# A change to a kernel

A Trainium2 kernel in raw Bass. Each change is traced through the code before it is run; then its result is given, and at the end why.

## The inputs

The reference program's inputs, by name, type and shape:

~~~text
x: float32 [4, 2048, 512]
ctx_1024: float32 [4, 77, 512]
mask_Bx1x1xS2_ik0: int32 [4, 1, 1, 77]
g_xattn: float32 [1]
g_ffn: float32 [1]
L0_xattn_Wq: float32 [512, 512]
L0_xattn_Wk: float32 [512, 512]
L0_xattn_Wv: float32 [512, 512]
L0_xattn_Wo: float32 [512, 512]
L0_ffn_w_gate: float32 [2048, 512]
L0_ffn_w_up: float32 [2048, 512]
L0_ffn_w_down: float32 [512, 2048]
~~~

## The kernel

This version passes the check below. Parts that the changes do not touch are left out, as marked.

~~~python
import concourse.bass as bass
from concourse import mybir
from contextlib import ExitStack
B, S, DM = 4, 2048, 512
NK = 77
NH, DH = 16, 32
FF = 2048
P = 128
GT = 512
TT = GT // P
NG = B * S // GT
GPB = S // GT
KC = DM // P
HC = P // DH
SROWS = HC * NK
PJ = 3
PR = -(-SROWS // PJ)
SW = (PJ - 1) * PR + P
VC = P + HC
FN = FF // GT
FK = FF // P
MAGIC = 1.5 * 2.0 ** 23
EPS = 1e-5
QSHIFT = 2.0 ** -9
TOP = 2.0 ** 14
TENSOR_ORDER = """
    A:q00 F:xq00 A:q10 F:xq10 F:gu00 A:q20 F:gu01 A:q30 F:gu02 A:s00 A:s01 F:gu03 F:xq20 A:s10 A:s11 F:xq30 F:gu10
    A:s20 A:s21 F:gu11 A:s30 A:s31 F:gu12 F:gu13 A:mT00 F:hT00 A:sc00 A:sc01 F:down00 A:sc02 F:gu20 A:sc10 A:pv00
    A:sc11 A:pv01 F:gu21 A:sc12 A:aT00 F:gu22 A:sc20 A:pv10 A:sc21 A:pv11 F:gu23 A:sc22 A:aT10 F:hT10 F:down10
    A:sc30 A:pv20 A:sc31 A:pv21 F:gu30 A:sc32 A:aT20 F:gu31 A:pv30 F:gu32 A:pv31 N:xT00 F:gu33 N:xT10 A:aT30 F:hT20
    N:xT20 F:down20 N:xT30 A:wo00 F:hT30 A:wo10 F:down30 A:wo20 A:wo30
"""
SCALAR_ORDER = """
    A:q00 F:xq00 A:q10 F:xq10 F:gu00 A:q20 F:gu01 A:q30 F:gu02 F:gu03 F:xq20 F:xq30 F:gu10 F:hq00 F:gu11 F:gu12
    F:gu13 F:hT00 F:hq10 A:sc00 A:sc01 A:sc02 F:gu20 A:sc10 A:sc11 F:gu21 A:sc12 A:aT00 F:gu22 A:sc20 A:sc21 F:gu23
    A:sc22 A:aT10 F:hT10 F:hq20 A:sc30 A:sc31 F:gu30 A:sc32 A:aT20 F:gu31 F:gu32 N:xT00 F:gu33 N:xT10 A:aT30 F:hT20
    F:hq30 N:xT20 N:xT30 F:hT30 A:zq00 A:zq10 A:zq20 A:zq30
"""
VECTOR_ORDER = """
    A:q00 A:q10 F:gu00 F:hm00 A:q20 F:gu01 F:hm01 A:q30 F:gu02 F:hm02 A:s00 A:s01 F:gu03 F:hm03 F:hs00 A:s10 A:s11
    F:gu10 F:hm10 A:s20 A:s21 F:gu11 F:hm11 A:s30 A:s31 F:gu12 F:hm12 A:mh00 F:gu13 F:hm13 F:hs10 A:mT00 A:sc00
    A:sc01 F:down00 A:sc02 F:gu20 F:hm20 A:sc10 A:pv00 A:sc11 A:pv01 F:gu21 F:hm21 A:sc12 A:aT00 F:gu22 F:hm22
    A:sc20 A:pv10 A:sc21 A:pv11 F:gu23 F:hm23 F:hs20 A:sc22 A:aT10 F:down10 A:sc30 A:pv20 A:sc31 A:pv21 N:ln00
    F:gu30 F:hm30 A:sc32 A:aT20 F:gu31 F:hm31 N:xn00 A:pv30 F:gu32 F:hm32 A:pv31 N:xT00 N:xn10 F:gu33 F:hm33 F:hs30
    N:xT10 N:xn20 A:aT30 N:xT20 N:xn30 F:down20 N:xT30 A:wo00 A:st00 A:zn00 A:za00 A:wo10 A:st10 F:down30 A:wo20
    A:st20 A:zn10 A:za10 A:wo30 A:st30 A:zn20 A:za20 A:zn30 A:za30
"""
TENSOR_FIRST = """
    A:q00 A:q10 A:q20 A:q30 A:s00 A:s01 A:s10 A:s11 A:s20 A:s21 A:s30 A:s31 A:mT00 A:sc00 A:sc01 A:sc02 A:sc10
    A:pv00 A:sc11 A:pv01 A:sc12 A:aT00 A:sc20 A:pv10 A:sc21 A:pv11 A:sc22 A:aT10 A:sc30 A:pv20 A:sc31 A:pv21 A:sc32
# ... lines 51 to 66 stand in the diff
    return [(w[0], w[2:-2], int(w[-2]), int(w[-1])) for w in order.split() if w[0] in parts]
def gated_cross_attention_and_ternary_ffn(nc, x, ctx4, mask_keys, mask_cols, mask_rows, gates, wqT, wkT, wvT, woT,
                                          wgT, wuT, wdT, ident_c, sel_c, tmask_c, bmask_c, out):
    f32, f16, bf16 = mybir.dt.float32, mybir.dt.float16, mybir.dt.bfloat16
    f8, i32, i16 = mybir.dt.float8e4, mybir.dt.int32, mybir.dt.int16
    ALU, ACT, AX = mybir.AluOpType, mybir.ActivationFunctionType, mybir.AxisListType
    RADD, RMAX = bass.bass_isa.ReduceOp.add, bass.bass_isa.ReduceOp.max
    x_v = x.rearrange("b s d -> (b s) d").rearrange("(g t p) d -> g p t d", t=TT, p=P)
    out_v = out.rearrange("b s d -> (b s) d").rearrange("(g t p) d -> g p t d", t=TT, p=P)
    ctx = ExitStack()
    with ctx:
        def sb(name, shape, dt):
            return ctx.enter_context(nc.sbuf_tensor(name, shape, dt))
        def sem(name):
            return ctx.enter_context(nc.semaphore(name))
        wq_hi, wq_lo = sb("wq_hi", [P, KC, DM], f16), sb("wq_lo", [P, KC, DM], f16)
        wo_hi, wo_lo = sb("wo_hi", [P, KC, DM], f16), sb("wo_lo", [P, KC, DM], f16)
        k_hi, k_lo = sb("k_hi", [P, B, KC, SW], f16), sb("k_lo", [P, B, KC, SW], f16)
        v_hi = sb("v_hi", [PR, B, KC, PJ, VC], f16)
        v_lo = sb("v_lo", [PR, B, KC, PJ, P], f16)
        tern = [sb(n, [P, 4 * FF], f8) for n in ("tern_gate", "tern_up", "tern_down")]
# ... lines 88 to 91 left out
        con = sb("con", [P, 40], f32)
        xbig = sb("xbig", [P, 3 * TT * DM], f32)
        xs = xbig[:, 0:2 * TT * DM].rearrange("p (u t d) -> p u t d", u=2, t=TT)
# ... lines 95 to 102 left out
        work = sb("work", [P, 5120], f32)
        p32 = work[:, 0:PJ * GT].rearrange("p (j n) -> p j n", j=PJ)
        p_hi = work[:, 1536:3072].bitcast(f16).rearrange("p (u j n) -> p u j n", u=2, j=PJ)
        p_lo = work[:, 3072:4608].bitcast(f16).rearrange("p (u j n) -> p u j n", u=2, j=PJ)
# ... lines 107 to 113 left out
        region = sb("region", [P, 4 * FF], f32)
        h = region[:, 0:2 * FF].rearrange("p (u n) -> p u n", u=2)
        hT = region[:, 2 * FF:3 * FF].bitcast(bf16).rearrange("p (u k n) -> p u k n", u=2, k=FK)
        o2 = sb("o2", [P, 2, DM], f32)
        xqT = region[:, 3 * FF:3 * FF + 1024].bitcast(bf16).rearrange("p (k n) -> p k n", k=KC)
        z = region[:, 3 * FF + 1024:].rearrange("p (u d) -> p u d", u=2)
        st1, mv1, rs1 = sb("st1", [P, TT, 6], f32), sb("mv1", [P, TT, 2], f32), sb("rs1", [P, 4, TT], f32)
        st2, mv2, rs2 = sb("st2", [P, TT, 6], f32), sb("mv2", [P, TT, 2], f32), sb("rs2", [P, TT, 4], f32)
        pace = sb("pace", [P, 1], f32)
        rcp = sb("rcp", [P, 2, 2, HC], f32)
        fs = sb("fs", [P, TT, 16], f32)
        AMAX, AQ, SQ, AQ2, CG, KAP, HMX, HCL, HAQ, HRC, HSC, HOUT = range(12)
        hmx = sb("hmx", [P, 2, FN], f32)
# ... lines 127 to 134 stand in the diff
        k_mm, v_mm, v_masked, v_split, v_blocks = (sem(n) for n in ("k_mm", "v_mm", "v_masked", "v_split", "v_blocks"))
# ... lines 136 to 142 stand in the diff
            sem(n) for n in ("ln1_stats", "ln1_rstd", "xn_ready", "xT_mm", "xT_hi_ready", "xT_lo_ready"))
        q_mm, q_hi_ready, q_lo_ready, s_mm, smax_ready, mhl_ready, mT_mm, mT_ready = (
            sem(n) for n in ("q_mm", "q_hi_ready", "q_lo_ready", "s_mm", "smax_ready", "mhl_ready", "mT_mm", "mT_ready"))
        st_mm, exp_ready, p_hi_ready, p_lo_ready, pv_mm, sum_rcp, norm_ready = (
            sem(n) for n in ("st_mm", "exp_ready", "p_hi_ready", "p_lo_ready", "pv_mm", "sum_rcp", "norm_ready"))
        aT_mm, aT_hi_ready, aT_lo_ready, wo_mm, x2_ready = (
            sem(n) for n in ("aT_mm", "aT_hi_ready", "aT_lo_ready", "wo_mm", "x2_ready"))
        ln2_stats, ln2_rstd, ln2_amax, ln2_scale, ffn_scalars, z_ready, z_norm, xqT_mm, xqT_ready = (
            sem(n) for n in ("ln2_stats", "ln2_rstd", "ln2_amax", "ln2_scale", "ffn_scalars", "z_ready", "z_norm",
                             "xqT_mm", "xqT_ready"))
        gate_mm, up_mm, z_scale, tanh_ready, silu_ready, hmul_ready, hmax_ready, hscale_ready, hq_ready, hT_mm, hT_ready = (
            sem(n) for n in ("gate_mm", "up_mm", "z_scale", "tanh_ready", "silu_ready", "hmul_ready", "hmax_ready", "hscale_ready",
                             "hq_ready", "hT_mm", "hT_ready"))
        down_mm, out_ready = sem("down_mm"), sem("out_ready")
        (GX, GF, WQM, WOM, KM, VM, S_WQ, S_WO, S_K, S_V, I_WQ, I_WO, I_K, I_V, ESC, YSC, M_G, M_U, M_D, R_G, R_U, R_D,
         CG0, KAP0, OUT0, ACC) = range(26)
        def c(i, n=1, rows=P):
            return con[0:rows, i:i + n]
        wk32, wv32, wq32, wo32 = (region[:, i * FF:(i + 1) * FF].rearrange("p (k n) -> p k n", k=KC) for i in range(4))
        ctx32 = work[:, 0:KC * B * NK].rearrange("p (k b n) -> p k b n", k=KC, b=B)
        kt32 = q32[:, 0:KC * B * NK].rearrange("p (c b n) -> p c b n", c=KC, b=B)
        v32 = aT[0:NK, :].rearrange("p (b n) -> p b n", b=B)
        vhi_t = work[0:NK, 0:1024].bitcast(f16).rearrange("p (b n) -> p b n", b=B)
        vlo_t = work[0:NK, 1024:2048].bitcast(f16).rearrange("p (b n) -> p b n", b=B)
        vhi_p = work[0:PR, 2048:5120].bitcast(f16).rearrange("p (j b n) -> p j b n", j=PJ, b=B)
        vlo_p = xbig[0:PR, 3072:6144].bitcast(f16).rearrange("p (j b n) -> p j b n", j=PJ, b=B)
        a_flat = at32[:, :, :, :].rearrange("p u t n -> p (u t n)")
        mi_cols = a_flat[:, 0:B * NK].bitcast(i32)
# ... lines 171 to 173 left out
        ksum, kn = nmax[:, 0, :].rearrange("p (c b) -> p c b", c=KC), nmax[:, 1, 0:B]
        kfix = aT[:, 0:KC * B * NK].rearrange("p (c b n) -> p c b n", c=KC, b=B)
        mi_keys, w_keys = nmax[0:NK, 1, 4:8].bitcast(i32), nmax[0:NK, 1, 8:12]
        none_kept = nmax[:, 1, 12:16]
        mi_rows, w_rows = nmax[0:PR, 2, 0:12].bitcast(i32), nmax[0:PR, 3, 0:12]
        bmask = sb("bmask", [PR, PJ, VC], f32)
        segments = []
        r = 0
        while r < SROWS:
            n = min(NK - r % NK, PR - r % PR)
            segments.append((r // PR, r % PR, r % NK, n))
            r += n
        ln1_sums, rstd_step, dve_loop, dve_quant, dve_ffn, ln2_halves, hout_ready = (
            sem(n) for n in ("ln1_sums", "rstd_step", "dve_loop", "dve_quant", "dve_ffn", "ln2_halves", "hout_ready"))
# ... lines 188 to 196 left out
        def _(sp):
            sp.dma_start(wk32, wkT.rearrange("(k p) n -> p k n", p=P)).then_inc(wk_in, 16)
            sp.dma_start(ctx32, ctx4.rearrange("(k p) b n -> p k b n", p=P)).then_inc(ctx_in, 16)
            for dst, src in ((ident[:, :], ident_c), (tmask[:, :], tmask_c), (bmask[:, :, :], bmask_c),
                             (mi_cols, mask_cols), (mi_keys, mask_keys), (mi_rows, mask_rows), (c(GX, 2), gates), (sel32, sel_c)):
                sp.dma_start(dst, src).then_inc(consts_in, 16)
            sp.dma_start(wv32, wvT.rearrange("(k p) n -> p k n", p=P)).then_inc(wv_in, 16)
            sp.dma_start(wq32, wqT.rearrange("(k p) n -> p k n", p=P)).then_inc(wq_in, 16)
            sp.dma_start(wo32, woT.rearrange("(k p) n -> p k n", p=P)).then_inc(wq_in, 16)
            for u in range(2):
                sp.sem_inc(out_free[u], 16)
# ... lines 208 to 236 stand in the diff
                    sp.dma_start(out_v[bass.ds(g, 1), :, t, :].rearrange("g p d -> (g p) d"), o2[:, t % 2, :]).then_inc(out_free[t % 2], 16)
            with sp.Fori(0, NG - 2) as g:
                sp.wait_ge(x2_ready, g * TT + TT)
                sp.wait_ge(x_in, g * 16 + 32)
                sp.dma_start(xs[:, bass.ds(g % 2, 1), :, :].rearrange("p u t d -> p (u t) d"),
                             x_v[bass.ds(g + 2, 1)].rearrange("g p t d -> (g p) t d")).then_inc(x_in, 16)
                store(g)
            with sp.Fori(NG - 2, NG) as g:
                store(g)
            for u in range(2):
                sp.wait_ge(out_free[u], 16 + 16 * NG * TT // 2)
        @block.gpsimd
        def _(pool):
            n_step = [0]
            def link(ins):
                n_step[0] += 1
                ins.then_inc(pool_step, 1)
                pool.wait_ge(pool_step, n_step[0])
            for b_ in (k_hi, k_lo):
                nc.gpsimd.memset(b_[:, :, :, :], 0.0).then_inc(cast_ready, 1)
            for i, value in enumerate((EPS, -0.5, 1.5)):
                nc.gpsimd.memset(lnc[:, i, :], value).then_inc(cast_ready, 1)
            pool.wait_ge(wmax_ready, 2)
            nc.gpsimd.partition_all_reduce(c(WQM, 2), c(WQM, 2), P, RMAX).then_inc(wmax_all, 1)
            pool.wait_ge(kmax_ready, 1)
            nc.gpsimd.partition_all_reduce(c(KM), c(KM), P, RMAX).then_inc(kmax_all, 1)
            def newton(ve, y, t1, t2, var, steps, last):
# ... lines 264 to 267 left out
                eps, neg_half, three_halves = (lnc[:, i, 0:n] for i in range(3))
                step(nc.gpsimd.tensor_tensor(ve, var, eps, ALU.add), 1)
                step(nc.gpsimd.tensor_tensor(y, ve, neg_half, ALU.pow), 2)
                step(nc.gpsimd.tensor_tensor(t1, y, y, ALU.mult), 3)
                step(nc.gpsimd.tensor_tensor(t2, t1, ve, ALU.mult), 4)
# ... lines 273 to 278 stand in the diff
            def ln2(g, before):
                for t in range(TT):
                    done = before + 7 * t
                    pool.wait_ge(ln2_stats, g * TT + (t + 1))
                    newton(*(rs2[:, t, i:i + 1] for i in range(4)), mv2[:, t, 1:2], done, ln2_rstd)
                    aq, cg, kap, sq = (fs[:, t, i:i + 1] for i in (AQ, CG, KAP, AQ2))
                    pool.wait_ge(ln2_scale, g * TT + (t + 1))
                    nc.gpsimd.tensor_tensor(cg, aq, c(CG0), ALU.mult).then_inc(ffn_scalars, 1)
# ... lines 287 to 306 stand in the diff
                ln2(g, g * RS + 12)
            ln2(NG - 1, (NG - 1) * RS + 6)
        @block.scalar
        def _(act):
            n_step = [0]
            def link(ins):
                n_step[0] += 1
                ins.then_inc(act_step, 1)
                act.wait_ge(act_step, n_step[0])
            act.wait_ge(consts_in, 16 * 8)
            link(nc.scalar.activation(c(GX, 2), c(GX, 2), ACT.Tanh))
            nc.scalar.activation(ident16[:, :], ident[:, :], ACT.Copy).then_inc(gate_tanh, 1)
            nc.scalar.activation(sel[:, :, :], sel32, ACT.Copy).then_inc(gate_tanh, 1)
            act.wait_ge(w_scaled, 1)
            nc.scalar.activation(wq_hi[:, :, :], wq32, ACT.Copy, scale=c(S_WQ)).then_inc(w_hi_ready, 1)
            nc.scalar.activation(wo_hi[:, :, :], wo32, ACT.Copy, scale=c(S_WO)).then_inc(w_hi_ready, 1)
            act.wait_ge(cast_ready, 2 + 3)
            act.wait_ge(k_scaled, 1)
            for hh in range(HC):
                rows = slice(hh * DH, (hh + 1) * DH)
# ... lines 327 to 339 stand in the diff
                                     saturate=False).then_inc(tern_ready, 1)
            def xT(g, t, _):
                act.wait_ge(xT_mm, g * TT + (t + 1))
                nc.scalar.activation(xT_hi[:, :, t * P:(t + 1) * P], pb[XBANK[t]][:, :].rearrange("p (c n) -> p c n", c=KC),
                                     ACT.Copy).then_inc(xT_hi_ready, 1)
            def q(g, cc, _):
                act.wait_ge(q_mm, g * KC + (cc + 1))
                nc.scalar.activation(q_hi[:, cc, :], pb[4 + cc][:, :], ACT.Copy, scale=QSHIFT).then_inc(q_hi_ready, 1)
            def sc(g, cc, j):
                k = g * (KC * PJ) + (cc * PJ + j + 1)
                act.wait_ge(st_mm, k)
                if cc:
# ... lines 352 to 358 stand in the diff
                nc.scalar.activation(p_hi[0:PR, cc % 2, j, :], pb[5 + j][0:PR, :], ACT.Exp, scale=c(ESC, rows=PR)).then_inc(p_hi_ready, 1)
            def a_high(g, cc, _):
                act.wait_ge(aT_mm, g * KC + (cc + 1))
                nc.scalar.activation(aT_hi[:, cc, :], pb[4][:, :], ACT.Copy).then_inc(aT_hi_ready, 1)
            def z_quant(g, t, _):
                act.wait_ge(z_scale, g * TT + (t + 1))
                nc.scalar.activation(z[:, t % 2, :], z[:, t % 2, :], ACT.Copy, bias=MAGIC,
                                     scale=fs[:, t, SQ:SQ + 1]).then_inc(z_ready, 1)
            def xq(f, t, _):
                act.wait_ge(xqT_mm, f * TT + (t + 1))
                nc.scalar.activation(xqT[:, :, t * P:(t + 1) * P],
                                     pb[3 - t % 2][:, 0:DM // 2].bitcast(i16).rearrange("p (c n) -> p c n", c=KC),
                                     ACT.Copy).then_inc(xqT_ready, 1)
            def gu(f, t, n):
# ... lines 373 to 377 left out
                nc.scalar.activation(h[:, t % 2, n * GT:(n + 1) * GT], pb[2 * (n % 2)][:, :], ACT.Tanh,
                                     scale=fs[:, t, CG:CG + 1]).then_inc(tanh_ready, 1)
            def hq(f, t, _):
                act.wait_ge(hscale_ready, f * TT + (t + 1))
                nc.scalar.activation(h[:, t % 2, :], h[:, t % 2, :], ACT.Copy, bias=MAGIC,
                                     scale=fs[:, t, HSC:HSC + 1]).then_inc(hq_ready, 1)
            def h_transposed(f, t, _):
                for half in range(2):
                    act.wait_ge(hT_mm, f * (TT * 2) + (2 * t + half + 1))
                    if half == 0 and t >= 2:
                        act.wait_ge(down_mm, f * TT + (t - 1))
                    nc.scalar.activation(hT[:, t % 2, 8 * half:8 * half + 8, :],
                                         pb[half][:, :].bitcast(i16).rearrange("p (c n) -> p c n", c=8),
# ... lines 391 to 403 stand in the diff
            turn(SCALAR_ORDER, "AF", NG - 1, f=NG - 2)
            turn(SCALAR_ORDER, "F", None, f=NG - 1)
        @block.vector
        def _(dve):
            n_step = [0]
            V = nc.vector
            def link(ins):
                n_step[0] += 1
                ins.then_inc(dve_step, 1)
                dve.wait_ge(dve_step, n_step[0])
            def power_scale(mx, s, inv, ready):
                link(V.tensor_scalar(mx, mx, 1e-20, None, ALU.max))
                link(V.tensor_scalar(mx.bitcast(i32), mx.bitcast(i32), 0x7F800000, None, ALU.bitwise_and))
                link(V.reciprocal(s, mx))
                link(V.tensor_scalar(s, s, TOP, None, ALU.mult))
                link(V.tensor_scalar(inv, mx, 1.0 / TOP, None, ALU.mult))
                V.memset(pace[:, :], 0.0).then_inc(ready, 1)
            dve.sem_inc(out_ready, 1)
            link(V.memset(con[:, 2:], 0.0))
            dve.wait_ge(consts_in, 16 * 8)
            link(V.tensor_scalar(keep_cols, mi_cols, 0, None, ALU.not_equal))
            link(V.tensor_scalar(drop_cols, keep_cols, -1.0, 1.0, ALU.mult, ALU.add))
            link(V.tensor_reduce(kn, keep_cols.rearrange("p (b n) -> p b n", b=B), AX.X, ALU.add))
            link(V.tensor_scalar(none_kept, kn, 0.0, None, ALU.is_equal))
            link(V.tensor_scalar(kn, kn, 1.0, None, ALU.max))
            link(V.reciprocal(kn, kn))
            link(V.tensor_scalar(w_keys, mi_keys, 0, None, ALU.not_equal))
            link(V.tensor_tensor(w_keys, w_keys, none_kept[0:NK, :], ALU.add))
            link(V.tensor_scalar(w_rows, mi_rows, 0, None, ALU.not_equal))
            link(V.tensor_tensor(w_rows.rearrange("p (j b) -> p j b", j=PJ), w_rows.rearrange("p (j b) -> p j b", j=PJ),
                                 none_kept[0:PR, :].unsqueeze(1).to_broadcast([PR, PJ, B]), ALU.add))
            dve.wait_ge(wq_in, 32)
            V.tensor_reduce(c(WQM), wq32, AX.XY, ALU.max, apply_absolute_value=True).then_inc(wmax_ready, 1)
            V.tensor_reduce(c(WOM), wo32, AX.XY, ALU.max, apply_absolute_value=True).then_inc(wmax_ready, 1)
            dve.wait_ge(wmax_all, 1)
            power_scale(c(WQM, 2), c(S_WQ, 2), c(I_WQ, 2), w_scaled)
            keep4 = keep_cols.rearrange("p (b n) -> p b n", b=B)
            drop4 = drop_cols.rearrange("p (b n) -> p b n", b=B)
            for cc in range(KC):
                dve.wait_ge(k_mm, cc + 1)
                src = pb[cc][:, 0:B * NK].rearrange("p (b n) -> p b n", b=B)
                ins = V.tensor_tensor(kt32[:, cc], src, keep4, ALU.mult)
            link(ins)
            link(V.tensor_reduce(ksum, kt32, AX.X, ALU.add))
            link(V.tensor_tensor(ksum, ksum, kn.unsqueeze(1).to_broadcast([P, KC, B]), ALU.mult))
            for cc in range(KC):
                ins = V.tensor_tensor(kfix[:, cc], drop4, ksum[:, cc, :].unsqueeze(2).to_broadcast([P, B, NK]), ALU.mult)
            link(ins)
# ... lines 452 to 460 stand in the diff
                dve.wait_ge(v_mm, b + 1)
# ... lines 462 to 477 stand in the diff
            def qstep(ins, n):
                ins.then_inc(dve_quant, 1)
                dve.wait_ge(dve_quant, n)
            def fstep(ins, n):
                ins.then_inc(dve_ffn, 1)
                dve.wait_ge(dve_ffn, n)
            def x_tile(g, t):
                return xs[:, bass.ds(g % 2, 1), t, :].rearrange("p u d -> p (u d)")
            def weight_mean(_, i, __):
                dve.wait_ge(wsum_quarter, 4 * (i + 1))
                V.tensor_reduce(c(M_G + i), c(ACC + 4 * i, 4), AX.X, ALU.add).then_inc(wsum_ready, 1)
# ... lines 489 to 502 stand in the diff
                    ins = V.bn_stats(st1[:, t, :], x_tile(g, t))
                ins.then_inc(ln1_sums, 1)
                dve.wait_ge(ln1_sums, g + 1)
                V.memset(pace[:, :], 0.0)
                for t in range(TT):
                    ins = V.bn_aggr(mv1[:, t, :], st1[:, t, :])
                ins.then_inc(ln1_stats, 1)
            def norm_tile(g, t, _):
# ... lines 511 to 514 left out
                V.tensor_scalar(xn[:, t % 2, :], x_tile(g, t), mv1[:, t, 0:1], rs1[:, 1, t:t + 1],
                                ALU.subtract, ALU.mult).then_inc(xn_ready, 1)
            def xT_low(g, t, _):
                dve.wait_ge(xT_hi_ready, g * TT + (t + 1))
                V.tensor_tensor(xT_lo[:, :, t * P:(t + 1) * P], pb[XBANK[t]][:, :].rearrange("p (c n) -> p c n", c=KC),
                                xT_hi[:, :, t * P:(t + 1) * P], ALU.subtract).then_inc(xT_lo_ready, 1)
            def q_low(g, cc, _):
                dve.wait_ge(q_hi_ready, g * KC + (cc + 1))
                V.scalar_tensor_tensor(q_lo[:, cc, :], pb[4 + cc][:, :], QSHIFT, q_hi[:, cc, :],
                                       ALU.mult, ALU.subtract).then_inc(q_lo_ready, 1)
            def s_max(g, t, half):
                for cc in (2 * half, 2 * half + 1):
                    dve.wait_ge(s_mm, g * (TT * KC) + (t * KC + cc + 1))
                    V.tensor_reduce(nmax[:, t, HC * cc:HC * (cc + 1)],
                                    pb[4 + cc][:, 0:SROWS].rearrange("p (h n) -> p h n", h=HC), AX.X, ALU.max,
                                    negate=True).then_inc(smax_ready, 1)
            def m_split(g, _, __):
                dve.wait_ge(smax_ready, g * (TT * KC) + TT * KC)
                step(V.tensor_copy(mhl[:, :, 0, :], nmax[:, :, :]), g * DS + 1)
                V.tensor_tensor(mhl[:, :, 1, :], nmax[:, :, :], mhl[:, :, 0, :], ALU.subtract).then_inc(mhl_ready, 1)
            def m_blocks(g, _, __):
                dve.wait_ge(mT_mm, g + 1)
                V.tensor_tensor(mT[:, :, :], pb[4][:, 0:64].bitcast(bf16).unsqueeze(1).to_broadcast([P, TT, P]),
                                tmask[:, :].unsqueeze(2).to_broadcast([P, TT, P]), ALU.mult).then_inc(mT_ready, 1)
            def p_low(g, cc, j):
                k = g * (KC * PJ) + (cc * PJ + j + 1)
                dve.wait_ge(exp_ready, k)
                dve.wait_ge(p_hi_ready, k)
                V.tensor_tensor(p_lo[0:PR, cc % 2, j, :], p32[0:PR, j, :], p_hi[0:PR, cc % 2, j, :],
                                ALU.subtract).then_inc(p_lo_ready, 1)
            def normalise(g, cc, hf):
                dve.wait_ge(pv_mm, g * (KC * 2) + (cc * 2 + hf + 1))
                src = pb[4][:, 0:2 * VC].rearrange("p (t n) -> p t n", t=2)
                step(V.reciprocal(rcp[:, hf, :, :], src[:, :, P:VC]), g * DS + (2 + 2 * cc + hf))
                V.tensor_tensor(at32[:, cc % 2, 2 * hf:2 * hf + 2, :].rearrange("p t (h d) -> p t h d", h=HC),
                                src[:, :, 0:P].rearrange("p t (h d) -> p t h d", h=HC),
                                rcp[:, hf, :, :].unsqueeze(3).to_broadcast([P, 2, HC, DH]), ALU.mult).then_inc(norm_ready, 1)
            def a_low(g, cc, _):
                dve.wait_ge(aT_hi_ready, g * KC + cc + 1)
                V.tensor_tensor(aT_lo[:, cc, :], pb[4][:, :], aT_hi[:, cc, :], ALU.subtract).then_inc(aT_lo_ready, 1)
            def residual(g, t, _):
# ... lines 556 to 558 left out
                V.scalar_tensor_tensor(x2[:, t, :], pb[4 + t][:, :], c(YSC), x_tile(g, t), ALU.mult, ALU.add).then_inc(x2_ready, 1)
            def ln2_tile(g, t, _):
# ... lines 561 to 565 left out
            def z_norm_tile(g, t, _):
                if first(g) and t == 0:
                    dve.wait_ge(tern_ready, 12)
# ... lines 569 to 571 left out
                V.tensor_scalar(z[:, t % 2, :], x2[:, t, :], mv2[:, t, 0:1], rs2[:, t, 1:2], ALU.subtract, ALU.mult).then_inc(z_norm, 1)
            def z_amax(g, t, _):
# ... lines 574 to 579 left out
            def gu(f, t, n):
# ... lines 581 to 583 left out
                V.scalar_tensor_tensor(ht, ht, 1.0, pb[2 * (n % 2)][:, :], ALU.add, ALU.mult).then_inc(silu_ready, 1)
# ... lines 585 to 591 left out
            def h_scale(f, t, _):
# ... lines 593 to 602 left out
            def output(f, t, _):
                dve.wait_ge(hout_ready, f * TT + (t + 1))
                dve.wait_ge(down_mm, f * TT + (t + 1))
                dve.wait_ge(out_free[t % 2], f * (16 * TT // 2) + 16 * (t // 2 + 1))
                V.scalar_tensor_tensor(o2[:, t % 2, :], pb[2][:, :], fs[:, t, HOUT:HOUT + 1], x2[:, t, :],
                                       ALU.mult, ALU.add).then_inc(out_ready, 1)
            pieces = {"A": {"q": q_low, "s": s_max, "mh": m_split, "mT": m_blocks, "sc": p_low, "pv": normalise, "aT": a_low,
# ... lines 610 to 638 stand in the diff
            turn(VECTOR_ORDER, "AF", NG - 1, f=NG - 2)
            turn(VECTOR_ORDER, "F", None, f=NG - 1)
        @block.tensor
        def _(pe):
            T = nc.tensor
            def mm3(dst, a_hi_, a_lo_, b_hi_, b_lo_, first, last):
                T.matmul(dst, a_hi_, b_hi_, start=first, stop=False)
                T.matmul(dst, a_hi_, b_lo_, start=False, stop=False)
                return T.matmul(dst, a_lo_, b_hi_, start=False, stop=last)
            pe.wait_ge(wk_in, 16)
            pe.wait_ge(ctx_in, 16)
            for cc in range(KC):
                for k in range(KC):
                    ins = T.matmul(pb[cc][:, 0:B * NK].rearrange("p (b n) -> p b n", b=B), wk32[:, k, cc * P:(cc + 1) * P],
                                   ctx32[:, k, :, 0:NK], start=(k == 0), stop=(k == KC - 1))
                ins.then_inc(k_mm, 1)
            pe.wait_ge(wv_in, 16)
            for b in range(B):
                for k in range(KC):
                    ins = T.matmul(pb[4 + b][0:NK, :], ctx32[:, k, b, 0:NK], wv32[:, k, :], start=(k == 0), stop=(k == KC - 1))
# ... lines 659 to 661 left out
            def keys(which, g, cc, lo, n):
                return which[:, batch_of(g), cc, lo:lo + n].rearrange("p b n -> p (b n)")
            def vals(which, g, cc, j):
                return which[:, batch_of(g), cc, j, :].rearrange("p b n -> p (b n)")
            def xT(g, t, _):
# ... lines 667 to 669 left out
                elif not first(g):
                    pe.wait_ge(p_hi_ready, (g - 1) * (KC * PJ) + ((KC - 1) * PJ + t + 1))
# ... lines 672 to 674 left out
            def q(g, cc, _):
# ... lines 676 to 679 left out
                for k in range(KC):
                    cols = slice(cc * P, (cc + 1) * P)
                    ins = mm3(pb[4 + cc][:, :], wq_hi[:, k, cols], wq_lo[:, k, cols], xT_hi[:, k, :], xT_lo[:, k, :], k == 0, k == KC - 1)
                ins.then_inc(q_mm, 1)
            def s(g, t, half):
                for cc in (2 * half, 2 * half + 1):
# ... lines 686 to 689 left out
                    T.matmul(pb[4 + cc][:, 0:SROWS], q_hi[:, cc, t * P:(t + 1) * P], keys(k_hi, g, cc, 0, SROWS),
                             start=True, stop=True).then_inc(s_mm, 1)
            def m_transpose(g, _, __):
                pe.wait_ge(mhl_ready, g + 1)
                T.transpose(pb[4][:, 0:64].bitcast(bf16), mhl[:, :, :, :].rearrange("p t u h -> p (t u h)"), ident16[:, :]).then_inc(mT_mm, 1)
            def scores(g, cc, j):
                if cc:
                    pe.wait_ge(p_hi_ready, g * (KC * PJ) + (cc * PJ + j + 1 - PJ))
                elif j == 0:
                    pe.wait_ge(mT_ready, g + 1)
                dst = pb[5 + j][:, :]
                mm3(dst, keys(k_hi, g, cc, j * PR, P), keys(k_lo, g, cc, j * PR, P), q_hi[:, cc, :], q_lo[:, cc, :], True, False)
                T.matmul(dst, sel[:, cc, j * PR:j * PR + P], mT[:, :, :].rearrange("p t n -> p (t n)"),
                         start=False, stop=True).then_inc(st_mm, 1)
# ... lines 704 to 710 stand in the diff
                else:
                    pe.wait_ge(norm_ready, g * (KC * 2) + (cc * 2 + 1))
                for t in (2 * hf, 2 * hf + 1):
                    o = (t % 2) * VC
                    tok = slice(t * P, (t + 1) * P)
                    for j in range(PJ):
                        hi = p_hi[0:PR, cc % 2, j, tok]
                        T.matmul(pb[4][:, o:o + VC], hi, vals(v_hi, g, cc, j), start=(j == 0), stop=False)
                        T.matmul(pb[4][:, o:o + P], hi, vals(v_lo, g, cc, j), start=False, stop=False)
                        ins = T.matmul(pb[4][:, o:o + VC], p_lo[0:PR, cc % 2, j, tok], vals(v_hi, g, cc, j), start=False, stop=(j == PJ - 1))
                ins.then_inc(pv_mm, 1)
            def attn_transpose(g, cc, _):
# ... lines 723 to 726 left out
            def wo(g, t, _):
                if t == 0:
                    pe.wait_ge(aT_lo_ready, g * KC + KC)
                elif t == 1:
                    pe.wait_ge(xT_lo_ready, last_x(g))
                    pe.wait_ge(p_hi_ready, g * (KC * PJ) + KC * PJ)
                tok = slice(t * P, (t + 1) * P)
                for cc in range(KC):
                    ins = mm3(pb[4 + t][:, :], aT_hi[:, cc, tok], aT_lo[:, cc, tok], wo_hi[:, cc, :], wo_lo[:, cc, :], cc == 0, cc == KC - 1)
# ... lines 736 to 738 left out
            def xq(f, t, _):
# ... lines 740 to 747 left out
            def gu(f, t, n):
                tok = slice(t * P, (t + 1) * P)
# ... lines 750 to 760 left out
                for w in range(2):
                    for k in range(KC):
                        ins = T.matmul(pb[2 * (n % 2) + w][:, :], xqT[:, k, tok],
                                       tern[w][:, k * FF + n * GT:k * FF + (n + 1) * GT], start=(k == 0), stop=(k == KC - 1))
                    ins.then_inc((gate_mm, up_mm)[w], 1)
            def h_transpose(f, t, _):
# ... lines 767 to 769 left out
                for half in range(2):
                    for k in range(8):
                        lo = (8 * half + k) * P
                        ins = T.transpose(pb[half][:, k * P // 2:(k + 1) * P // 2].bitcast(bf16), low_words(h[:, t % 2, lo:lo + P]), ident16[:, :])
# ... lines 774 to 786 left out
            def turn(order, parts, g, n=None, f=None):
                for part, name, a, b in steps(order, parts):
                    pieces[part][name]({"A": g, "N": n, "F": f, "W": None}[part], a, b)
            pe.wait_ge(v_masked, B)
            turn(TENSOR_ORDER, "N", None, n=0)
            pe.wait_ge(q_weights, 2)
            pe.wait_ge(k_blocks, 1)
# ... lines 794 to 798 left out
def _constants():
    import numpy as np
    sel = np.zeros((P, KC, SW), np.float32)
    bmask = np.zeros((PR, PJ, VC), np.float32)
    for row in range(SROWS):
# ... lines 804 to 809 left out
    return np.eye(P, dtype=np.float32), sel, tmask, bmask
def kernel(x, ctx_1024, mask_Bx1x1xS2_ik0, g_xattn, g_ffn, L0_xattn_Wq, L0_xattn_Wk, L0_xattn_Wv, L0_xattn_Wo,
# ... lines 812 to 820 left out
    rows = np.concatenate([heads, np.zeros((B, PR * PJ - SROWS), mask.dtype)], 1)
    ctxT = np.asarray(ctx_1024).transpose(2, 0, 1)
    ident, sel, tmask, bmask = _constants()
# ... lines 824 to 845 left out
~~~

## The check

Each version is built for the chip and then run in the instruction-level simulator with its race detector on. The run must end, and the outputs must be finite and agree with the reference within bounds. A version can fail by a data race, a semaphore race, a deadlock, NaN or inf, wrong values, a read of memory that it has not written, or a refusal by the build. The simulator fills memory that was never written with NaN and refuses most reads of bytes that still belong to an earlier tile. The race detector takes semaphore waits and drains, with what follows from them, as order. Queue order serves between TensorE's matmuls and transposes, except in the row-tile case below; on another engine it does not order a compute instruction's write after an earlier compute instruction's read, whatever the distance. It also counts as data races, when nothing orders them, two engines on one PSUM bank and 32-partition quadrant, reads included; two matmuls from different row tiles of one tiling mode into one bank and quadrant; and two Pool instructions in which different Q7 cores both read or both write the same 16 partitions, the cores being counted from each operand's start partition. A wait on an engine's compute instruction covers its earlier compute instructions. Most reads of SBUF or PSUM bytes last written under another tensor's name are refused, padding included.

## Change 1, to the kernel above

~~~diff
--- before.py
+++ after.py
@@ -51,16 +51,17 @@
     A:aT20 A:pv30 A:pv31 N:xT00 N:xT10 A:aT30 N:xT20 N:xT30 A:wo00 A:wo10 A:wo20 A:wo30
 """
 SCALAR_FIRST = """
-    A:q00 A:q10 A:q20 A:q30 W:ws00 W:ws01 W:ws02 W:ws03 W:wr00 W:wr01 W:wr02 W:wr03 W:wt00 W:wt01 W:wt02 W:wt03
-    A:sc00 A:sc01 A:sc02 A:sc10 A:sc11 A:sc12 A:aT00 A:sc20 A:sc21 A:sc22 A:aT10 A:sc30 A:sc31 A:sc32 A:aT20 N:xT00
-    N:xT10 A:aT30 N:xT20 N:xT30 W:ws10 W:ws11 W:ws12 W:ws13 W:wr10 W:wr11 W:wr12 W:wr13 W:wt10 W:wt11 W:wt12 W:wt13
-    W:ws20 W:ws21 W:ws22 W:ws23 W:wr20 W:wr21 W:wr22 W:wr23 W:wt20 W:wt21 W:wt22 W:wt23 A:zq00 A:zq10 A:zq20 A:zq30
+    A:q00 A:q10 A:q20 A:q30 W:ws00 W:ws01 W:ws02 W:ws03 W:wt00 W:wt01 W:wt02 W:wt03 A:sc00 A:sc01 A:sc02 A:sc10
+    A:sc11 A:sc12 A:aT00 A:sc20 A:sc21 A:sc22 A:aT10 A:sc30 A:sc31 A:sc32 A:aT20 N:xT00 N:xT10 A:aT30 N:xT20 N:xT30
+    W:ws10 W:ws11 W:ws12 W:ws13 W:wt10 W:wt11 W:wt12 W:wt13 W:ws20 W:ws21 W:ws22 W:ws23 W:wt20 W:wt21 W:wt22 W:wt23
+    A:zq00 A:zq10 A:zq20 A:zq30
 """
 VECTOR_FIRST = """
-    A:q00 A:q10 A:q20 A:q30 W:wm00 W:wc00 W:wc01 W:wc02 W:wc03 N:ln00 A:s00 A:s01 A:s10 A:s11 A:s20 A:s21 A:s30
-    A:s31 A:mh00 A:mT00 A:sc00 A:sc01 A:sc02 A:sc10 A:pv00 A:sc11 A:pv01 A:sc12 A:aT00 A:sc20 A:pv10 A:sc21 A:pv11
-    A:sc22 A:aT10 A:sc30 A:pv20 A:sc31 A:pv21 A:sc32 A:aT20 N:xn00 A:pv30 A:pv31 N:xT00 N:xn10 N:xT10 N:xn20 A:aT30
-    N:xT20 N:xn30 N:xT30 A:wo00 A:st00 W:wm10 W:wc10 W:wc11 W:wc12 W:wc13 W:wm20 W:wc20 W:wc21 W:wc22 W:wc23 A:zn00
+    A:q00 A:q10 A:q20 A:q30 W:vb00 W:vb10 W:vb20 W:vb30 W:wm00 W:wu00 W:wu01 W:wu02 W:wu03 W:wc00 W:wc01 W:wc02
+    W:wc03 N:ln00 A:s00 A:s01 A:s10 A:s11 A:s20 A:s21 A:s30 A:s31 A:mh00 A:mT00 A:sc00 A:sc01 A:sc02 A:sc10 A:pv00
+    A:sc11 A:pv01 A:sc12 A:aT00 A:sc20 A:pv10 A:sc21 A:pv11 A:sc22 A:aT10 A:sc30 A:pv20 A:sc31 A:pv21 A:sc32 A:aT20
+    N:xn00 A:pv30 A:pv31 N:xT00 N:xn10 N:xT10 N:xn20 A:aT30 N:xT20 N:xn30 N:xT30 A:wo00 A:st00 W:wm10 W:wu10 W:wu11
+    W:wu12 W:wu13 W:wc10 W:wc11 W:wc12 W:wc13 W:wm20 W:wu20 W:wu21 W:wu22 W:wu23 W:wc20 W:wc21 W:wc22 W:wc23 A:zn00
     A:za00 A:wo10 A:st10 A:wo20 A:st20 A:zn10 A:za10 A:wo30 A:st30 A:zn20 A:za20 A:zn30 A:za30
 """
 def steps(order, parts):
@@ -127,8 +128,7 @@
         lnc = sb("lnc", [P, 3, TT], f32)
         pb = [ctx.enter_context(nc.psum_tensor(f"bank{i}", [P, 512], f32)) for i in range(8)]
         consts_in, wq_in, wk_in, wv_in, ctx_in = (sem(n) for n in ("consts_in", "wq_in", "wk_in", "wv_in", "ctx_in"))
-        tern_in, x_in, out_free = sem("tern_in"), sem("x_in"), [sem(f"out_free{u}") for u in range(2)]
-        vp_in = sem("vp_in")
+        x_in, out_free = sem("x_in"), [sem(f"out_free{u}") for u in range(2)]
         dve_step, act_step, pool_step = sem("dve_step"), sem("act_step"), sem("pool_step")
         wmax_ready, wmax_all, kmax_ready, kmax_all, vmax_ready, vmax_all = (
             sem(n) for n in ("wmax_ready", "wmax_all", "kmax_ready", "kmax_all", "vmax_ready", "vmax_all"))
@@ -136,7 +136,8 @@
         k_scaled, v_scaled, w_scaled, k_hi_ready, w_hi_ready, q_weights, k_blocks, attn_scales = (
             sem(n) for n in ("k_scaled", "v_scaled", "w_scaled", "k_hi_ready", "w_hi_ready", "q_weights", "k_blocks",
                              "attn_scales"))
-        wsum_quarter, wmean_ready, wround_ready = sem("wsum_quarter"), sem("wmean_ready"), sem("wround_ready")
+        tern_in, vp_in = [sem(f"tern_in{j}") for j in range(4)], [sem(f"vp_in{n}") for n in range(2)]
+        wsum_quarter, wmean_ready, wupper_ready = sem("wsum_quarter"), sem("wmean_ready"), sem("wupper_ready")
         wsum_ready, wsum_all, wclip_ready, tern_ready, gate_tanh, cast_ready = (
             sem(n) for n in ("wsum_ready", "wsum_all", "wclip_ready", "tern_ready", "gate_tanh", "cast_ready"))
         ln1_stats, ln1_rstd, xn_ready, xT_mm, xT_hi_ready, xT_lo_ready = (
@@ -208,29 +209,25 @@
             sp.dma_start(xs[:, 0, :, :], x_v[0]).then_inc(x_in, 16)
             def weight_quarter(i, j):
                 w = (wgT, wuT, wdT)[i]
-                sp.dma_start(region[:, j * FF:(j + 1) * FF], w[:, j * FF:(j + 1) * FF]).then_inc(tern_in, 16)
+                sp.dma_start(region[:, j * FF:(j + 1) * FF], w[:, j * FF:(j + 1) * FF]).then_inc(tern_in[j], 16)
             sp.wait_ge(v_mm, B)
             weight_quarter(0, 0)
-            sp.wait_ge(tern_in, 16)
             weight_quarter(0, 1)
-            sp.wait_ge(v_split, 2)
-            for src, dst in ((vhi_t, vhi_p), (vlo_t, vlo_p)):
-                for j, row, key, n in segments:
-                    sp.dma_start(dst[row:row + n, j, :, :], src[key:key + n, :, :]).then_inc(vp_in, 16)
-            for i in range(3):
+            sp.wait_ge(q_weights, 1)
+            weight_quarter(0, 2)
+            sp.wait_ge(q_weights, 2)
+            weight_quarter(0, 3)
+            for n, (src, dst) in enumerate(((vhi_t, vhi_p), (vlo_t, vlo_p))):
+                sp.wait_ge(v_split, n + 1)
+                for j, row, key, rows in segments:
+                    sp.dma_start(dst[row:row + rows, j, :, :], src[key:key + rows, :, :]).then_inc(vp_in[n], 16)
+            sp.wait_ge(v_blocks, B + 1)
+            sp.wait_ge(x_in, 16)
+            sp.dma_start(xs[:, 1, :, :], x_v[1]).then_inc(x_in, 16)
+            for i in (1, 2):
                 for j in range(4):
-                    if 4 * i + j < 2:
-                        continue
-                    if i == 0:
-                        sp.wait_ge(q_weights, j - 1)
-                    else:
-                        sp.wait_ge(tern_ready, 4 * (i - 1) + j + 1)
-                    sp.wait_ge(tern_in, 16 * (4 * i + j))
+                    sp.wait_ge(tern_ready, 4 * (i - 1) + j + 1)
                     weight_quarter(i, j)
-                    if 4 * i + j == 3:
-                        sp.wait_ge(v_blocks, 2)
-                        sp.wait_ge(x_in, 16)
-                        sp.dma_start(xs[:, 1, :, :], x_v[1]).then_inc(x_in, 16)
             def store(g):
                 for t in range(TT):
                     sp.wait_ge(out_ready, g * TT + (t + 2))
@@ -273,6 +270,9 @@
                 step(nc.gpsimd.tensor_tensor(t1, t2, neg_half, ALU.mult), 5)
                 step(nc.gpsimd.tensor_tensor(t1, t1, three_halves, ALU.add), 6)
                 nc.gpsimd.tensor_tensor(y, y, t1, ALU.mult).then_inc(last, 1)
+            def weight_sum(i):
+                pool.wait_ge(wsum_ready, i + 1)
+                nc.gpsimd.partition_all_reduce(c(M_G + i), c(M_G + i), P, RADD).then_inc(wsum_all, 1)
             def ln1(g, done):
                 pool.wait_ge(ln1_stats, g + 1)
                 newton(*(rs1[:, i, :] for i in range(4)), mv1[:, :, 1], done, ln1_rstd)
@@ -287,20 +287,19 @@
                     nc.gpsimd.tensor_tensor(sq, aq, aq, ALU.mult).then_inc(rstd_step, 1)
                     pool.wait_ge(rstd_step, done + 7)
                     nc.gpsimd.tensor_tensor(kap, sq, c(KAP0), ALU.mult).then_inc(ffn_scalars, 1)
-            ln1(0, 0)
             pool.wait_ge(vmax_ready, 1)
             nc.gpsimd.partition_all_reduce(c(VM), c(VM), P, RMAX).then_inc(vmax_all, 1)
+            ln1(0, 0)
+            weight_sum(0)
             pool.wait_ge(consts_in, 16 * 8)
-            pool.wait_ge(vp_in, 16 * 2 * len(segments))
+            pool.wait_ge(vp_in[1], 16 * len(segments))
             for b in range(B):
                 ins = nc.gpsimd.tensor_tensor(v_lo[:, b, :, :, :], vlo_p[:, :, b, :].rearrange("p j (c n) -> p c j n", c=KC),
                                               bmask[:, :, 0:P].unsqueeze(1).to_broadcast([PR, KC, PJ, P]), ALU.mult)
             ins.then_inc(v_blocks, 1)
-            for i in range(3):
-                pool.wait_ge(wsum_ready, i + 1)
-                nc.gpsimd.partition_all_reduce(c(M_G + i), c(M_G + i), P, RADD).then_inc(wsum_all, 1)
-                if i == 0:
-                    ln1(1, 6)
+            ln1(1, 6)
+            weight_sum(1)
+            weight_sum(2)
             ln2(0, 12)
             with pool.Fori(1, NG - 1) as g:
                 ln1(g + 1, g * RS + 6)
@@ -327,13 +326,9 @@
                 nc.scalar.activation(k_hi[rows, :, :, hh * NK:(hh + 1) * NK], kt32[rows].rearrange("p c b n -> p b c n"),
                                      ACT.Copy, scale=con[rows, S_K:S_K + 1]).then_inc(k_hi_ready, 1)
             def weight_sum(_, i, j):
-                act.wait_ge(tern_in, 16 * (4 * i + j + 1))
+                act.wait_ge(tern_in[j], 16 * (i + 1))
                 nc.scalar.activation(tern[i][:, j * FF:(j + 1) * FF], region[:, j * FF:(j + 1) * FF], ACT.Abs,
                                      saturate=False, accum_out=c(ACC + 4 * i + j)).then_inc(wsum_quarter, 1)
-            def weight_round(_, i, j):
-                act.wait_ge(wmean_ready, i + 1)
-                nc.scalar.activation(region[:, j * FF:(j + 1) * FF], region[:, j * FF:(j + 1) * FF], ACT.Copy, bias=MAGIC,
-                                     scale=c(R_G + i)).then_inc(wround_ready, 1)
             def weight_ternary(_, i, j):
                 act.wait_ge(wclip_ready, 4 * i + j + 1)
                 nc.scalar.activation(tern[i][:, j * FF:(j + 1) * FF], region[:, j * FF:(j + 1) * FF], ACT.Copy, bias=-MAGIC,
@@ -352,7 +347,7 @@
                     act.wait_ge(p_lo_ready, k - PJ)
                 elif j == 0 and first(g):
                     act.wait_ge(attn_scales, 1)
-                    act.wait_ge(v_blocks, 2)
+                    act.wait_ge(v_blocks, B + 1)
                 nc.scalar.activation(p32[0:PR, j, :], pb[5 + j][0:PR, :], ACT.Exp, scale=c(ESC, rows=PR)).then_inc(exp_ready, 1)
                 if j == 0 and cc >= 2:
                     act.wait_ge(pv_mm, g * (KC * 2) + 2 * (cc - 1))
@@ -391,13 +386,13 @@
                                          ACT.Copy).then_inc(hT_ready, 1)
             pieces = {"A": {"q": q, "sc": sc, "aT": a_high, "zq": z_quant}, "N": {"xT": xT},
                       "F": {"xq": xq, "gu": gu, "hq": hq, "hT": h_transposed},
-                      "W": {"ws": weight_sum, "wr": weight_round, "wt": weight_ternary}}
+                      "W": {"ws": weight_sum, "wt": weight_ternary}}
             def turn(order, parts, g, n=None, f=None):
                 for part, name, a, b in steps(order, parts):
                     pieces[part][name]({"A": g, "N": n, "F": f, "W": None}[part], a, b)
-            turn(SCALAR_ORDER, "N", None, n=0)
             act.wait_ge(v_scaled, 1)
             nc.scalar.activation(vhi_t, v32, ACT.Copy, scale=c(S_V, rows=NK)).then_inc(v_split, 1)
+            turn(SCALAR_ORDER, "N", None, n=0)
             turn(SCALAR_FIRST, "ANW", 0, n=1)
             with act.Fori(1, NG - 1) as g:
                 turn(SCALAR_ORDER, "ANF", g, n=g + 1, f=g - 1)
@@ -452,9 +447,6 @@
             kflat, kfix_flat = q32[:, 0:KC * B * NK], aT[:, 0:KC * B * NK]
             link(V.tensor_tensor(kflat, kflat, kfix_flat, ALU.add))
             V.tensor_reduce(c(KM), kflat, AX.X, ALU.max, apply_absolute_value=True).then_inc(kmax_ready, 1)
-            for n, (w, hi, lo, s_) in enumerate(((wq32, wq_hi, wq_lo, S_WQ), (wo32, wo_hi, wo_lo, S_WO))):
-                dve.wait_ge(w_hi_ready, n + 1)
-                V.scalar_tensor_tensor(lo[:, :, :], w, c(s_), hi[:, :, :], ALU.mult, ALU.subtract).then_inc(q_weights, 1)
             dve.wait_ge(kmax_all, 1)
             power_scale(c(KM), c(S_K), c(I_K), k_scaled)
             for b in range(B):
@@ -462,16 +454,6 @@
                 V.tensor_scalar(v32[:, b, :], pb[4 + b][0:NK, :], w_keys[:, b:b + 1], None, ALU.mult).then_inc(v_masked, 1)
             dve.wait_ge(v_masked, B)
             V.tensor_reduce(c(VM, rows=NK), aT[0:NK, :], AX.X, ALU.max, apply_absolute_value=True).then_inc(vmax_ready, 1)
-            for hh in range(HC):
-                rows = slice(hh * DH, (hh + 1) * DH)
-                dve.wait_ge(k_hi_ready, hh + 1)
-                cols = slice(hh * NK, (hh + 1) * NK)
-                for b in range(B):
-                    ins = V.scalar_tensor_tensor(k_lo[rows, b, :, cols], kt32[rows, :, b, :], con[rows, S_K:S_K + 1],
-                                                 k_hi[rows, b, :, cols], ALU.mult, ALU.subtract)
-            ins.then_inc(k_blocks, 1)
-            link(V.tensor_tensor(c(ESC), c(I_WQ), c(I_K), ALU.mult))
-            V.tensor_scalar(c(ESC), c(ESC), DH ** -0.5 / QSHIFT, None, ALU.mult).then_inc(attn_scales, 1)
             def step(ins, n):
                 ins.then_inc(dve_loop, 1)
                 dve.wait_ge(dve_loop, n)
@@ -489,14 +471,23 @@
                 dve.wait_ge(wsum_all, i + 1)
                 link(V.tensor_scalar(c(M_G + i), c(M_G + i), 1.0 / (DM * FF), EPS, ALU.mult, ALU.max))
                 V.reciprocal(c(R_G + i), c(M_G + i)).then_inc(wmean_ready, 1)
+                dve.wait_ge(wmean_ready, i + 1)
                 if i == 2:
                     link(V.tensor_scalar(c(CG0), c(M_G), 0.5, None, ALU.mult))
                     link(V.tensor_tensor(c(KAP0), c(CG0), c(M_U), ALU.mult))
                     link(V.tensor_tensor(c(OUT0), c(M_D), c(GF), ALU.mult))
-            def weight_clip(_, i, j):
-                dve.wait_ge(wround_ready, 4 * i + j + 1)
-                V.tensor_scalar(region[:, j * FF:(j + 1) * FF], region[:, j * FF:(j + 1) * FF], MAGIC - 1.0, MAGIC + 1.0,
-                                ALU.max, ALU.min).then_inc(wclip_ready, 1)
+            def value_blocks(_, b, __):
+                dve.wait_ge(vp_in[0], 16 * len(segments))
+                V.tensor_tensor(v_hi[:, b, :, :, 0:P], vhi_p[:, :, b, :].rearrange("p j (c n) -> p c j n", c=KC),
+                                bmask[:, :, 0:P].unsqueeze(1).to_broadcast([PR, KC, PJ, P]), ALU.mult).then_inc(v_blocks, 1)
+            def weight_upper(_, i, j):
+                dve.wait_ge(wmean_ready, i + 1)
+                V.tensor_scalar(region[:, j * FF:(j + 1) * FF], region[:, j * FF:(j + 1) * FF], c(R_G + i), 1.0,
+                                ALU.mult, ALU.min).then_inc(wupper_ready, 1)
+            def weight_lower(_, i, j):
+                dve.wait_ge(wupper_ready, 4 * i + j + 1)
+                V.tensor_scalar(region[:, j * FF:(j + 1) * FF], region[:, j * FF:(j + 1) * FF], -1.0, MAGIC,
+                                ALU.max, ALU.add).then_inc(wclip_ready, 1)
             def ln1(g, _, __):
                 dve.wait_ge(x_in, g * 16 + 16)
                 for t in range(TT):
@@ -610,29 +601,37 @@
                             "wo": residual, "st": ln2_tile, "zn": z_norm_tile, "za": z_amax},
                       "N": {"ln": ln1, "xn": norm_tile, "xT": xT_low},
                       "F": {"gu": gu, "hm": h_amax, "hs": h_scale, "down": output},
-                      "W": {"wm": weight_mean, "wc": weight_clip}}
+                      "W": {"vb": value_blocks, "wm": weight_mean, "wu": weight_upper, "wc": weight_lower}}
             def turn(order, parts, g, n=None, f=None):
                 for part, name, a, b in steps(order, parts):
                     pieces[part][name]({"A": g, "N": n, "F": f, "W": None}[part], a, b)
-            ln1(0, 0, 0)
+            for n, (w, hi, lo, s_) in enumerate(((wq32, wq_hi, wq_lo, S_WQ), (wo32, wo_hi, wo_lo, S_WO))):
+                dve.wait_ge(w_hi_ready, n + 1)
+                V.scalar_tensor_tensor(lo[:, :, :], w, c(s_), hi[:, :, :], ALU.mult, ALU.subtract).then_inc(q_weights, 1)
+            V.memset(vhi_p[PR - PR % 32:PR, PJ - 1, :, :], 0.0)
+            link(V.memset(vlo_p[PR - PR % 32:PR, PJ - 1, :, :], 0.0))
             dve.wait_ge(vmax_all, 1)
             power_scale(c(VM), c(S_V), c(I_V), v_scaled)
-            turn(VECTOR_ORDER.replace("N:ln00", ""), "N", None, n=0)
-            V.memset(vhi_p[PR - PR % 32:PR, PJ - 1, :, :], 0.0)
-            link(V.memset(vlo_p[PR - PR % 32:PR, PJ - 1, :, :], 0.0))
+            ln1(0, 0, 0)
+            for hh in range(HC):
+                rows = slice(hh * DH, (hh + 1) * DH)
+                dve.wait_ge(k_hi_ready, hh + 1)
+                cols = slice(hh * NK, (hh + 1) * NK)
+                for b in range(B):
+                    ins = V.scalar_tensor_tensor(k_lo[rows, b, :, cols], kt32[rows, :, b, :], con[rows, S_K:S_K + 1],
+                                                 k_hi[rows, b, :, cols], ALU.mult, ALU.subtract)
+            ins.then_inc(k_blocks, 1)
             dve.wait_ge(v_split, 1)
             V.scalar_tensor_tensor(vlo_t, v32, c(S_V, rows=NK), vhi_t, ALU.mult, ALU.subtract).then_inc(v_split, 1)
+            turn(VECTOR_ORDER.replace("N:ln00", ""), "N", None, n=0)
+            link(V.tensor_tensor(c(ESC), c(I_WQ), c(I_K), ALU.mult))
+            V.tensor_scalar(c(ESC), c(ESC), DH ** -0.5 / QSHIFT, None, ALU.mult).then_inc(attn_scales, 1)
             link(V.tensor_tensor(c(YSC), c(I_WO), c(I_V), ALU.mult))
             dve.wait_ge(gate_tanh, 2)
             link(V.tensor_tensor(c(YSC), c(YSC), c(GX), ALU.mult))
             for j in range(PJ):
                 V.tensor_tensor(v_hi[:, :, :, j, P:VC], bmask[:, j, P:VC].unsqueeze(1).unsqueeze(1).to_broadcast([PR, B, KC, HC]),
                                 w_rows[:, j * B:(j + 1) * B].unsqueeze(2).unsqueeze(3).to_broadcast([PR, B, KC, HC]), ALU.mult)
-            dve.wait_ge(vp_in, 16 * 2 * len(segments))
-            for b in range(B):
-                ins = V.tensor_tensor(v_hi[:, b, :, :, 0:P], vhi_p[:, :, b, :].rearrange("p j (c n) -> p c j n", c=KC),
-                                      bmask[:, :, 0:P].unsqueeze(1).to_broadcast([PR, KC, PJ, P]), ALU.mult)
-            ins.then_inc(v_blocks, 1)
             turn(VECTOR_FIRST, "ANW", 0, n=1)
             with dve.Fori(1, NG - 1) as g:
                 turn(VECTOR_ORDER, "ANF", g, n=g + 1, f=g - 1)
@@ -704,7 +703,7 @@
             def weighted(g, cc, hf):
                 if hf == 0:
                     if cc == 0 and first(g):
-                        pe.wait_ge(v_blocks, 2)
+                        pe.wait_ge(v_blocks, B + 1)
                     pe.wait_ge(p_lo_ready, g * (KC * PJ) + (cc * PJ + PJ))
                     if cc:
                         pe.wait_ge(aT_lo_ready, g * KC + cc)
~~~

### Trace

1. Hunks in order.
- SCALAR_FIRST drops `W:wr..`. VECTOR_FIRST adds `W:vb00`..`vb30` after `A:q30`, and `W:wu..` before each group of `wc`.
- `tern_in` becomes four semaphores and `vp_in` two; `wround_ready` becomes `wupper_ready`.
- SP: weight quarters lose their serial waits. High value blocks go at `v_split` 1, low ones at 2. `xs[:, 1]` waits for `v_blocks` B+1.
- Pool: `vmax` moves before `ln1(0, 0)`, and `weight_sum(0)` before the `v_lo` product.
- ACT: `weight_round` goes; `vhi_t` moves before the N turn; the `v_blocks` wait becomes 5.
- DVE: the `q_weights`, `k_lo`, ESC and memset blocks move; `value_blocks`, `weight_upper` and `weight_lower` are new.
- PE: the `v_blocks` wait becomes 5.

2. Constants: SROWS = 4·77 = 308, PR = 103, PR − PR % 32 = 96. Segment starts are 0, 77, 103, 154, 206, 231, so there are 6 segments. Each `vp_in[n]` reaches 96, and `16 * len(segments)` is 96. In block j = 2 rows 0 to 101 are loaded and row 102 comes only from the memset of rows 96:103.

3. Can a segment DMA precede the memset, now that it waits only for `v_split` 1? The DVE issues both memsets, the second under `link`, then `power_scale(..., v_scaled)`. ACT waits `v_scaled, 1` and writes `vhi_t` with `v_split` 1. SP waits for that. The linked wait on the second memset also covers the first, so the order is memset, `v_scaled`, `v_split`, DMA. The low DMAs wait for 2, which the DVE raises after `dve.wait_ge(v_split, 1)`. No wait on `v_split` can be met by a different increment.

4. Does the earlier memset hit live bytes? `vhi_p` is work columns 2048:5120; `ctx32` ends at 1232. `vlo_p` is xbig 3072:6144; `xs[:, 0]` is 0:2048. The address of `sel32` is left out, but ACT reads it before `wq_hi` and `wo_hi`, and the DVE has waited `w_hi_ready` 2 before the memset. That read is ordered wherever `sel32` lies.

5. `vhi_t` (0:1024) overlays `ctx32`, which PE reads. `v_scaled` follows `vmax_all`, `vmax_ready`, `v_masked` and `v_mm` 4, so PE is finished. `vlo_t` reaches 2048 under the same chain.

6. `v_blocks`: the DVE gives 4, Pool 1, and every wait asks for B+1 = 5, which needs all of them. `xs[:, 1]` (2048:4096) overlaps `vlo_p`; its DMA waits for 5, hence for Pool's last read. ACT's `p32` and `p_hi` overwrite `vhi_t`, `vlo_t` and `vhi_p` after 5 as well; the DMA reads of the sources ended before `vp_in` was full. PE's read of `v_hi` columns P:VC, written without an increment, is covered because later DVE instructions raise `v_blocks`.

7. Weight quarters. Quarter (0,0) replaces `wk32` and (0,1) `wv32` after `v_mm` 4, which follows PE's key matmuls. (0,2) waits `q_weights` 1 and (0,3) `q_weights` 2; both come after the DVE waited for ACT's high casts. Middle trip: quarter (1,2) waits `tern_ready` 3, raised by `wt02`, whose `wclip_ready` 3 follows the DVE rewrite. ACT then waits `tern_in[2]` at 32. Last: (2,3) waits `tern_ready` 8, then `tern_in[3]` 48. Only one DMA per semaphore is in flight, since ACT's first wait lies before the second DMA. The loss of serial waits matters only between disjoint quarters.

8. Does the DVE see the loaded weights, and does its write come after ACT's sum? `weight_mean` waits `wsum_quarter` 4(i+1), which ACT raises after reading each quarter. `wu` then waits `wmean_ready` i+1, covering R_G. `wc` waits `wupper_ready` 4i+j+1, and ACT `wclip_ready`. The chain is closed for i = 0, 1, 2.

9. Values: min(w·r, 1), then max(−1) + MAGIC, then ACT's −MAGIC. Clipping at whole numbers before rounding gives the same ternary value as rounding first. The product now gets its own fp32 rounding; only near-exact halves could move. Operands are fp32 in SBUF, in `weight_upper` with one pointer scalar and an immediate, and input and output coincide exactly.

10. Deadlock. Pool: `vmax_ready` is raised before the DVE needs `vmax_all`; `ln1(0)` follows the DVE's statistics; `weight_sum(0)` needs `wm00`, which needs ACT's `ws00..03`, after q. The `vb` pieces before `wm00` need `vp_in[0]`, fed by SP without Pool. Pool then does `v_lo`, raising the fifth `v_blocks`; SP loads `xs[:, 1]`; `N:ln00` goes on. `weight_sum(1)` waits for `wm10`, after `st00`; `ln2(0)` comes after `weight_sum(2)` and `zn00` after `wc23`. ACT's `wt00`..`wt03` precede `sc00`, and the DVE's `wc00`..`wc03` precede `s00`, which does not need `sc`. ACT waits `v_scaled` before N, while the DVE reaches it without N. No cycle appears.

11. `k_lo` now stands just ahead of the N turn. PE still waits `k_blocks` 1 before q, so ACT's writes into `q32` bytes, where `kt32` lies, follow the reads. Removed with the move: the ESC `link`, which used to cover `k_lo` before DVE writes in the turn. Could `xn` share bytes with `kt32`? Then the DVE's own write after read would be unordered, because `dve.wait_ge(v_split, 1)` is met by ACT. The allocation of `xn` is left out, as are its waits; no printed line shows an overlap.

12. Likewise, could `xn` share bytes with `vlo_p` or `vhi_p`, whose DMAs now overlap the first N turn? Work 0:4608 holds the p buffers while `xn00` of the next group is written in the steady loop, so that part is excluded. The rest of xbig is not shown. `xT_hi` and `xT_lo` cannot lie there, since the passing order already let those DMAs run before q read them.

13. Other checks: ESC and `attn_scales` come before FIRST, and ACT still waits `attn_scales` 1 at the first exponent. `weight_mean` for i = 2 reads M_D after a link. The semaphore count grows by four. `vb` writes distinct slices, and token `vb30` yields b = 3.

14. No printed line gives a failure. The riskiest new access is the high-block DMA into `vhi_p` beside the memset, closed by the `link` before `v_scaled`. The remaining doubt is the lost ESC link and the unseen aliases of `xn`, which would show as a data race. The forecast is a pass.

Verdict before the run: it passes the check (chance of passing: 76 in 100).

### Result

The version passed the check.

## Why change 1 passed

A near version failed with a data race:

~~~text
RaceCondition: Single-core race (core 0)
WRITE(work) without proper synchronization with prior op WRITE(work) which is DVE instruction #51, but this WRITE is only synchronized with DVE instructions through #50. The current op is SDMA packets on HWDGE queue of SP (qSPDynamicHW) engines 0,1,2,3,4,5,6,7,8,9,10 (#23 on engine 0).
Prior Instruction I-1343 : DVE Memset out=[dt.uint32@work_set+495616:[[5120, 7], [1, 1024]]] mode=Const constant=0 
[cut]
~~~

From that version to this one:

~~~diff
--- before.py
+++ after.py
@@ -482,4 +482,5 @@
                                 bmask[:, :, 0:P].unsqueeze(1).to_broadcast([PR, KC, PJ, P]), ALU.mult).then_inc(v_blocks, 1)
             def weight_upper(_, i, j):
+                dve.wait_ge(wmean_ready, i + 1)
                 V.tensor_scalar(region[:, j * FF:(j + 1) * FF], region[:, j * FF:(j + 1) * FF], c(R_G + i), 1.0,
                                 ALU.mult, ALU.min).then_inc(wupper_ready, 1)
@@ -608,8 +609,8 @@
                 dve.wait_ge(w_hi_ready, n + 1)
                 V.scalar_tensor_tensor(lo[:, :, :], w, c(s_), hi[:, :, :], ALU.mult, ALU.subtract).then_inc(q_weights, 1)
+            V.memset(vhi_p[PR - PR % 32:PR, PJ - 1, :, :], 0.0)
+            link(V.memset(vlo_p[PR - PR % 32:PR, PJ - 1, :, :], 0.0))
             dve.wait_ge(vmax_all, 1)
             power_scale(c(VM), c(S_V), c(I_V), v_scaled)
-            V.memset(vhi_p[PR - PR % 32:PR, PJ - 1, :, :], 0.0)
-            link(V.memset(vlo_p[PR - PR % 32:PR, PJ - 1, :, :], 0.0))
             ln1(0, 0, 0)
             for hh in range(HC):
~~~

The change starts the high value-block DMAs at `sp.wait_ge(v_split, n + 1)` with n = 0, so the first increment of `v_split`, made by ACT after `vhi_t`, releases them. They share block j = 2 with `V.memset(vhi_p[PR - PR % 32:PR, PJ - 1, :, :], 0.0)`: the memset covers rows 96 to 102, the last segment rows 25 to 101.

What keeps the order is that both memsets stand before `power_scale(c(VM), c(S_V), c(I_V), v_scaled)`, the second under `link`. By the check's rule, a wait on an engine's compute instruction covers its earlier compute instructions. So `v_scaled`, ACT's `act.wait_ge(v_scaled, 1)` and SP's wait on `v_split` carry the memset's completion to the DMA.

The near version had the memsets after `power_scale`. The chain then ended one instruction short, as the message says: the memset is DVE instruction #51, the DMA synchronised "through #50". Its offset 495616 is 96·5120 + 4096, hence row 96, column 4096 of `work`: `vhi_p` at j = 2. The DMA is likely the 77-row segment at row 25: 77 = 7·11 fits engines 0 to 10.

The kernel before the change had one wait, `sp.wait_ge(v_split, 2)`, met only after the linked memsets. The near version's missing wait in `weight_upper` plays no part in this message.

The trace in hindsight. The forecast was right. Step 3 decided it, naming the chain memset, `v_scaled`, `v_split`, DMA; step 14 ranked that access as the riskiest, and the near version's message is that race.

Step 12 overreaches with "Work 0:4608 holds the p buffers while `xn00` of the next group is written": `N:xn00` stands after `A:sc32` in VECTOR_ORDER, so the DVE has already issued the last reads of `p32` (0:1536). Of the halves, `pv30` and `pv31` still need only u = 1, columns 2304:3072 and 3840:4608.

Step 10's "fed by SP without Pool" is too strong: `vp_in[0]` follows `v_split` 1, which follows `v_scaled` and so Pool's `vmax_all`; there is no cycle because Pool now issues that reduction before `ln1(0, 0)` and `weight_sum(0)`.

Steps 11 and 12 rested on the unprinted allocation of `xn`. The passing run shows no race there, so that doubt is settled for the simulator; on a chip, not run.

To carry over. When a change lets a DMA start at an earlier semaphore value, list every engine read or write of the DMA's destination rows that must precede it, and check that each stands before the increment that begins the new chain or is ordered before the DMA by another wait or drain. A padding memset left just after that increment is not covered.
